# A change to a kernel

A Trainium2 kernel in Tile for eight cores. Each change is traced through the code before it is run; then its result is given, and at the end why.

## The inputs

From the reference program:

~~~python
kernel_name = 'mk_adj_ffn_d1_adj_512_3b07e3'
def setup_float32(seed: int = 0):
    np.random.seed(seed)
    _w = jnp.asarray
    def _rec_inputs():
        import jax
        import jax.numpy as jnp
        _gk = jax.random.key(0)
        x = -0.0005207 + 1.001 * jax.random.normal(jax.random.fold_in(_gk, 1), (4096, 512), jnp.float32)
        _w = (1.0 + jnp.arange(4096, dtype=jnp.float32)) ** -0.5
        _w = _w / _w.mean()
        _pij = jnp.clip(0.00390625 * _w[:, None] * _w[None, :], 0.0, 1.0)
        _a = jax.random.uniform(jax.random.fold_in(_gk, 2), (4096, 4096)) < _pij
        _af = _a.astype(jnp.float32)
        adj = _af
        return x, adj
    x, adj = _rec_inputs()
    def _L0_gnn_setup():
        import jax, jax.numpy as jnp
        import numpy as np
        N = 4096
        INPUT_DIM = 512
        KEY_DIM = 64
        OUT_DIM = 512
        N_HEADS = 8
        IDENTITY_BIAS = 0.01
        MASK_VAL = 1e+16
        def _xavier(key, shape, gain=np.sqrt(2.0)):
            std = gain * np.sqrt(2.0 / (shape[-2] + shape[-1]))
            return jax.random.normal(key, shape, dtype=jnp.float32) * np.float32(std)
        key = jax.random.key(0)
        kx, ka, kk, kq, kv, ko = jax.random.split(key, 6)
        node_matrix = jax.random.normal(kx, (N, INPUT_DIM), dtype=jnp.float32)
        adjacency_matrix = jax.random.bernoulli(ka, 0.01, (N, N)).astype(jnp.float32)
        Wks = _xavier(kk, (N_HEADS, INPUT_DIM, KEY_DIM))
        Wqs = _xavier(kq, (N_HEADS, INPUT_DIM, KEY_DIM))
        Wvs = _xavier(kv, (N_HEADS, INPUT_DIM, KEY_DIM))
        Wo = _xavier(ko, (N_HEADS, KEY_DIM, OUT_DIM))
        return {'node_matrix': node_matrix, 'adjacency_matrix': adjacency_matrix, 'Wks': Wks, 'Wqs': Wqs, 'Wvs': Wvs, 'Wo': Wo}
    _L0_gnn_all = _L0_gnn_setup()
    _L0_gnn_in = {k: v for k, v in _L0_gnn_all.items() if k in ('Wks', 'Wqs', 'Wvs', 'Wo', )}
    del _L0_gnn_all
    def _L0_ffn_setup():
        import jax, jax.numpy as jnp
        import numpy as np
        B, T, D = (4, 2048, 512)
        E, H, K = (8, 512, 2)
        key = jax.random.key(0)
        ks = jax.random.split(key, 8)
        s_in = 1.0 / np.sqrt(D)
        s_h = 1.0 / np.sqrt(H)
        return {'x': jax.random.normal(ks[0], (B, T, D), dtype=jnp.float32), 'Wg': jax.random.uniform(ks[1], (D, E), jnp.float32, -s_in, s_in), 'bg': jax.random.uniform(ks[2], (E,), jnp.float32, -s_in, s_in), 'W1': jax.random.uniform(ks[3], (E, D, H), jnp.float32, -s_in, s_in), 'b1': jax.random.uniform(ks[4], (E, H), jnp.float32, -s_in, s_in), 'W2': jax.random.uniform(ks[5], (E, H, H), jnp.float32, -s_h, s_h), 'b2': jax.random.uniform(ks[6], (E, H), jnp.float32, -s_h, s_h)}
    _L0_ffn_all = _L0_ffn_setup()
    _L0_ffn_in = {k: v for k, v in _L0_ffn_all.items() if k in ('Wg', 'bg', 'W1', 'b1', 'W2', 'b2', )}
    del _L0_ffn_all
    return {
        "x": x,
        "adj": adj,
        "L0_gnn_Wks": _L0_gnn_in["Wks"],
        "L0_gnn_Wqs": _L0_gnn_in["Wqs"],
        "L0_gnn_Wvs": _L0_gnn_in["Wvs"],
        "L0_gnn_Wo": _L0_gnn_in["Wo"],
        "L0_ffn_Wg": _L0_ffn_in["Wg"],
        "L0_ffn_bg": _L0_ffn_in["bg"],
        "L0_ffn_W1": _L0_ffn_in["W1"],
        "L0_ffn_b1": _L0_ffn_in["b1"],
        "L0_ffn_W2": _L0_ffn_in["W2"],
        "L0_ffn_b2": _L0_ffn_in["b2"],
    }
def setup_inputs():
    return {k: jnp.asarray(v).astype(jnp.bfloat16) for k, v in setup_float32(0).items()}
~~~

## The kernel

This version passes the check below.

~~~python
import math
import concourse.bass as bass
from concourse import mybir
BF = mybir.dt.bfloat16
F32 = mybir.dt.float32
AF = mybir.ActivationFunctionType
OP = mybir.AluOpType
AX = mybir.AxisListType
RANKS = ("core_a", "core_b", "hbm")
N, D, H, KD, E = 4096, 512, 8, 64, 8
NT = N // 8
P = 128
NC = NT // P
NP = H // 2
KT = D // P
VW = KD + 1
KVW = NT + NC * 2 * VW
LN_EPS = 1e-5
DIAG = math.exp(0.01)
EXP_SET = "natural_log_exp_and_others"
def input_shard_spec():
    return {"x": (RANKS, None), "adj": (RANKS, None)}
def kernel(tc, ins, outs):
    nc = tc.nc
    x, adj = ins["x"], ins["adj"]
    out = outs[0]
    groups = [list(range(8))]
    pid = nc.vector.partition_id()
    with (
        tc.tile_pool(name="const", bufs=1) as cst,
        tc.tile_pool(name="kv", bufs=1) as kvp,
        tc.tile_pool(name="adjn", bufs=1) as adjn,
        tc.tile_pool(name="adjt", bufs=2) as adjt,
        tc.tile_pool(name="pt", bufs=3) as ptp,
        tc.tile_pool(name="pm", bufs=4) as pmp,
        tc.tile_pool(name="wk", bufs=2) as wk,
        tc.tile_pool(name="wk1", bufs=1) as wk1,
        tc.tile_pool(name="dram", bufs=2, space=bass.MemoryType.DRAM) as drp,
        tc.tile_pool(name="sc", bufs=2, space=bass.MemoryType.PSUM) as scp,
        tc.tile_pool(name="pv", bufs=1, space=bass.MemoryType.PSUM) as pvp,
        tc.tile_pool(name="ms", bufs=2, space=bass.MemoryType.PSUM) as msp,
    ):
        nc.scalar.preload_act_table_set(EXP_SET)
        xs = cst.tile([P, NC, D], BF, name="xs")
        nc.sync.dma_start(out=xs[:], in_=x[:, :].rearrange("(t p) d -> p t d", p=P))
        wpool_cm = tc.tile_pool(name="wqkv", bufs=1)
        wp = wpool_cm.__enter__()
        wts = {}
        for nm in ("Wks", "Wqs", "Wvs"):
            w = wp.tile([P, KT, H, KD], BF, name=nm)
            src = ins["L0_gnn_" + nm]
            for k in range(KT):
                nc.sync.dma_start(
                    out=w[:, k], in_=src[:, k * P:(k + 1) * P, :].rearrange("h p c -> p h c")
                )
            wts[nm] = w
        adj_nat = []
        def load_adj(c):
            t = adjn.tile([P, N], BF, name="adj_nat")
            nc.sync.dma_start(out=t[:], in_=adj[c * P:(c + 1) * P, :])
            return t
        adj_nat.append(load_adj(0))
        ident = cst.tile([P, P], BF, name="ident")
        nc.vector.memset(ident[:], 1.0)
        nc.gpsimd.affine_select(
            out=ident[:], in_=ident[:], compare_op=OP.is_equal, fill=0.0, base=0,
            pattern=[[-1, P]], channel_multiplier=1,
        )
        eyeb = cst.tile([P, P], BF, name="eyeb")
        nc.vector.tensor_scalar_mul(eyeb[:], ident[:], DIAG)
        eps = cst.tile([P, 1], F32, name="eps")
        nc.vector.memset(eps[:], LN_EPS)
        sel = cst.tile([P, E, P], BF, name="sel")
        nc.vector.memset(sel[:], 1.0)
        nc.gpsimd.affine_select(
            out=sel[:], in_=sel[:], compare_op=OP.is_equal, fill=0.0, base=0,
            pattern=[[-1, E], [0, P]], channel_multiplier=1,
        )
        def layernorm(dst, src):
            st = wk.tile([P, 6], F32, name="ln_st")
            nc.vector.bn_stats(st[:], src)
            mv = wk.tile([P, 2], F32, name="ln_mv")
            nc.vector.bn_aggr(mv[:], st[:])
            lnv = wk.tile([P, 1], F32, name="ln_lv")
            nc.scalar.activation(lnv[:], mv[:, 1:2], AF.Ln, bias=eps[:])
            rstd = wk.tile([P, 1], F32, name="ln_rs")
            nc.scalar.activation(rstd[:], lnv[:], AF.Exp, scale=-0.5)
            nc.vector.tensor_scalar(dst, src, mv[:, 0:1], rstd[:], op0=OP.subtract, op1=OP.mult)
        xnT = wp.tile([P, KT, NT], BF, name="xnT")
        for t in range(NC):
            xn = wk.tile([P, D], BF, name="xn")
            layernorm(xn[:], xs[:, t, :])
            tp = scp.tile([P, KT, P], BF, name="sc")
            for k in range(KT):
                nc.tensor.transpose(tp[:, k, :], xn[:, k * P:(k + 1) * P], ident[:])
            nc.vector.tensor_copy(xnT[:, :, t * P:(t + 1) * P], tp[:])
        qT = cst.tile([P, NP, NT], BF, name="qT")
        kv_all = [kvp.tile([P, 8, KVW], BF, name=f"kv_all{p}") for p in range(NP)]
        kv_mine = [wp.tile([P, KVW], BF, name=f"kv_mine{p}") for p in range(NP)]
        for p in range(NP):
            nc.gpsimd.memset(kv_mine[p][:, NT:], 1.0)
        with tc.collective(
            replica_groups=groups, shared_outs=[t[:] for t in kv_all], sems=NP
        ) as cc:
            for p in range(NP):
                ps = scp.tile([P, NT], F32, name="sc")
                for k in range(KT):
                    nc.tensor.matmul(ps[:], wts["Wks"][:, k, 2 * p:2 * p + 2, :], xnT[:, k, :],
                                     start=k == 0, stop=k == KT - 1)
                nc.vector.tensor_copy(kv_mine[p][:, :NT], ps[:])
                ps = scp.tile([P, NC, 2, KD], F32, name="sc")
                for t in range(NC):
                    for k in range(KT):
                        nc.tensor.matmul(ps[:, t], xnT[:, k, t * P:(t + 1) * P],
                                         wts["Wvs"][:, k, 2 * p:2 * p + 2, :],
                                         start=k == 0, stop=k == KT - 1)
                nc.scalar.copy(
                    kv_mine[p][:, NT:].rearrange("p (t h v) -> p t h v", t=NC, h=2)[:, :, :, :KD],
                    ps[:],
                )
                cc.remote_dma_broadcast_einops(
                    kv_all[p][:], kv_mine[p][:], remote_sem=cc.sems[p], repeat="R p f -> S p R f"
                )
                ps = scp.tile([P, NT], F32, name="sc")
                for k in range(KT):
                    nc.tensor.matmul(ps[:], wts["Wqs"][:, k, 2 * p:2 * p + 2, :], xnT[:, k, :],
                                     start=k == 0, stop=k == KT - 1)
                nc.scalar.mul(qT[:, p, :], ps[:], KD ** -0.5)
            for p in range(NP):
                cc.wait_inc(cc.sems[p], 16, acquire=[kv_all[p][:]])
        def transpose_adj(c):
            an = adj_nat[c]
            off = pid * NT + c * P
            nc.vector.tensor_max(an[:, bass.ds(off, P)], an[:, bass.ds(off, P)], eyeb[:])
            at = adjt.tile([P, N // P, P], BF, name="adj_T")
            adj_T[c] = at
            for b in range(4):
                tp = msp.tile([P, 8, P], BF, name="ms")
                for j in range(8):
                    kt = b * 8 + j
                    nc.tensor.transpose(tp[:, j, :], an[:, kt * P:(kt + 1) * P], ident[:])
                nc.vector.tensor_copy(at[:, b * 8:(b + 1) * 8, :], tp[:])
                yield
        adj_T = [None] * NC
        for _ in transpose_adj(0):
            pass
        wpool_cm.__exit__(None, None, None)
        moe_cm = tc.tile_pool(name="moe", bufs=1, reuse_waits="tile")
        moe = moe_cm.__enter__()
        b1T = moe.tile([P, E, KT], BF, name="b1T")
        nc.sync.dma_start(out=b1T[:], in_=ins["L0_ffn_b1"][:, :].rearrange("e (m p) -> p e m", p=P))
        wg = moe.tile([P, KT, E], BF, name="wg")
        nc.sync.dma_start(out=wg[:], in_=ins["L0_ffn_Wg"][:, :].rearrange("(k p) e -> p k e", p=P))
        bg = moe.tile([P, E], BF, name="bg")
        nc.sync.dma_start(out=bg[:], in_=ins["L0_ffn_bg"][None, :].to_broadcast([P, E]))
        b2 = moe.tile([P, D], BF, name="b2")
        nc.vector.memset(b2[:], 0.0)
        nc.sync.dma_start(out=b2[:E, :], in_=ins["L0_ffn_b2"][:, :])
        wo = moe.tile([P, KT, D], BF, name="wo")
        nc.sync.dma_start(
            out=wo[:], in_=ins["L0_gnn_Wo"][:, :, :].rearrange("h k o -> (h k) o").rearrange(
                "(k p) o -> p k o", p=P)
        )
        adj_nat.append(load_adj(1))
        w1 = [moe.tile([P, KT, D], BF, name=f"w1_{e}") for e in range(E)]
        w2 = [moe.tile([P, KT, D], BF, name=f"w2_{e}") for e in range(E)]
        for e in range(E):
            nc.sync.dma_start(out=w1[e][:], in_=ins["L0_ffn_W1"][e].rearrange("(k p) o -> p k o", p=P))
        for e in range(E):
            nc.sync.dma_start(out=w2[e][:], in_=ins["L0_ffn_W2"][e].rearrange("(k p) o -> p k o", p=P))
        def attention(c, o_bf, fill):
            for p in range(NP):
                pv = [pvp.tile([P, 2 * VW], F32, name=f"pv{i}") for i in range(2)]
                kv = kv_all[p]
                for g in range(8):
                    s = scp.tile([P, 2, NT], F32, name="sc")
                    for j in range(NC):
                        for h in range(2):
                            nc.tensor.matmul(
                                s[:, h, j * P:(j + 1) * P],
                                kv[h * KD:(h + 1) * KD, g, j * P:(j + 1) * P],
                                qT[h * KD:(h + 1) * KD, p, c * P:(c + 1) * P],
                                start=True, stop=True,
                            )
                    pt = ptp.tile([P, 2, NT], BF, name="pt")
                    nc.scalar.activation(pt[:], s[:], AF.Exp)
                    pm = pmp.tile([P, 2, NT], BF, name="pm")
                    msk = adj_T[c][:, g * NC:(g + 1) * NC, :].rearrange("p a b -> p (a b)")
                    eng = nc.gpsimd if g % 4 == 1 else nc.vector
                    eng.tensor_tensor(pm[:], pt[:], msk[:, None, :].to_broadcast([P, 2, NT]),
                                      op=OP.mult)
                    for j in range(NC):
                        for h in range(2):
                            v0 = NT + (j * 2 + h) * VW
                            for f in range(2):
                                nc.tensor.matmul(
                                    pv[f][:, h * VW:(h + 1) * VW],
                                    pm[f * KD:(f + 1) * KD, h, j * P:(j + 1) * P],
                                    kv[f * KD:(f + 1) * KD, g, v0:v0 + VW],
                                    start=g == 0 and j == 0 and h == 0,
                                    stop=g == 7 and j == NC - 1 and h == 1,
                                    skip_group_check=True,
                                )
                    next(fill, None)
                oa = wk.tile([P, 2, VW], F32, name="oa")
                nc.vector.tensor_copy(oa[:], pv[0][:].rearrange("p (h v) -> p h v", h=2))
                ob = wk.tile([P, 2, VW], F32, name="ob")
                nc.vector.tensor_tensor(ob[:], oa[:], pv[1][:].rearrange("p (h v) -> p h v", h=2),
                                        op=OP.add)
                rc = wk.tile([P, 2, 1], F32, name="rc")
                nc.vector.reciprocal(rc[:], ob[:, :, KD:])
                for h in range(2):
                    nc.vector.tensor_scalar_mul(
                        o_bf[:, (2 * p + h) * KD:(2 * p + h + 1) * KD], ob[:, h, :KD], rc[:, h, :])
        def post(c, o_bf):
            last = c == NC - 1
            tp = msp.tile([P, KT, P], BF, name="ms")
            for k in range(KT):
                nc.tensor.transpose(tp[:, k, :], o_bf[:, k * P:(k + 1) * P], ident[:])
            oT = wk1.tile([P, KT, P], BF, name="oT")
            nc.vector.tensor_copy(oT[:], tp[:])
            yield
            ps = msp.tile([P, D], F32, name="ms")
            for k in range(KT):
                nc.tensor.matmul(ps[:], oT[:, k, :], wo[:, k, :], start=k == 0, stop=k == KT - 1)
            x1 = wk.tile([P, D], F32, name="x1")
            nc.vector.tensor_tensor(x1[:], ps[:], xs[:, c, :], op=OP.add)
            xn = wk1.tile([P, D], BF, name="xn2")
            layernorm(xn[:], x1[:])
            yield
            tp = msp.tile([P, KT, P], BF, name="ms")
            for k in range(KT):
                nc.tensor.transpose(tp[:, k, :], xn[:, k * P:(k + 1) * P], ident[:])
            xT = wk1.tile([P, KT, P], BF, name="xT2")
            nc.vector.tensor_copy(xT[:], tp[:])
            yield
            lg = msp.tile([P, E], F32, name="ms")
            for k in range(KT):
                nc.tensor.matmul(lg[:], xT[:, k, :], wg[:, k, :], start=k == 0, stop=k == KT - 1)
            lgs = wk1.tile([P, E], F32, name="lgs")
            nc.vector.tensor_tensor(lgs[:], lg[:], bg[:], op=OP.add)
            mx = wk1.tile([P, 8], F32, name="mx")
            nc.vector.max(mx[:], lgs[:])
            nm = wk1.tile([P, 1], F32, name="nm")
            nc.vector.tensor_scalar_mul(nm[:], mx[:, 0:1], -1.0)
            ge = wk1.tile([P, E], F32, name="ge")
            nc.scalar.activation(ge[:], lgs[:], AF.Exp, bias=nm[:])
            gm = wk1.tile([P, E], F32, name="gm")
            den = wk1.tile([P, 1], F32, name="den")
            nc.vector.scalar_tensor_tensor(gm[:], lgs[:], mx[:, 1:2], ge[:], op0=OP.is_ge,
                                           op1=OP.mult, accum_out=den[:])
            rd = wk1.tile([P, 1], F32, name="rd")
            nc.vector.reciprocal(rd[:], den[:])
            gp = wk1.tile([P, P], BF, name="gp")
            nc.gpsimd.memset(gp[:], 0.0)
            nc.vector.tensor_scalar_mul(gp[:, :E], gm[:], rd[:])
            gtp = msp.tile([P, P], BF, name="ms")
            nc.tensor.transpose(gtp[:], gp[:], ident[:])
            gT = wk1.tile([P, P], BF, name="gT")
            nc.vector.tensor_copy(gT[:], gtp[:])
            yield
            gbc = wk1.tile([P, E, P], BF, name="gbc")
            for b in range(2):
                gb = msp.tile([P, 4, P], F32, name="ms")
                for e in range(4):
                    nc.tensor.matmul(gb[:, e], sel[:, b * 4 + e, :], gT[:], start=True, stop=True)
                nc.vector.tensor_copy(gbc[:, b * 4:(b + 1) * 4, :], gb[:])
            yield
            hp = wk1.tile([P, E, KT, P], BF, name="hp")
            for e in range(E):
                ps = msp.tile([P, KT, P], F32, name="ms")
                for m in range(KT):
                    for k in range(KT):
                        nc.tensor.matmul(ps[:, m], w1[e][:, k, m * P:(m + 1) * P], xT[:, k, :],
                                         start=k == 0, stop=k == KT - 1)
                nc.vector.tensor_tensor(hp[:, e], ps[:],
                                        b1T[:, e, :, None].to_broadcast([P, KT, P]), op=OP.add)
                if last:
                    nc.scalar.activation(hp[:, e], hp[:, e], AF.Gelu)
                    nc.vector.tensor_tensor(hp[:, e], hp[:, e],
                                            gbc[:, e, None, :].to_broadcast([P, KT, P]), op=OP.mult)
                yield
            if not last:
                for b in range(2):
                    sl = slice(b * 4, (b + 1) * 4)
                    nc.scalar.activation(hp[:, sl], hp[:, sl], AF.Gelu)
                nc.scalar.preload_act_table_set(EXP_SET)
                for b in range(2):
                    sl = slice(b * 4, (b + 1) * 4)
                    nc.vector.tensor_tensor(hp[:, sl], hp[:, sl],
                                            gbc[:, sl, None, :].to_broadcast([P, 4, KT, P]), op=OP.mult)
            yield
            y = msp.tile([P, D], F32, name="ms")
            nc.tensor.matmul(y[:], gT[:], b2[:], start=True, stop=False)
            for e in range(E):
                for k in range(KT):
                    nc.tensor.matmul(y[:], hp[:, e, k, :], w2[e][:, k, :], start=False,
                                     stop=e == E - 1 and k == KT - 1)
                yield
            ot = wk1.tile([P, D], BF, name="ot")
            nc.vector.tensor_tensor(ot[:], y[:], x1[:], op=OP.add)
            oall = drp.tile([8, P, D], BF, name="oall")
            with tc.collective(replica_groups=groups, shared_outs=[oall[:]], sems=1) as cc:
                cc.remote_dma_broadcast_einops(oall[:], ot[:], remote_sem=cc.sems[0],
                                               repeat="R p f -> S R p f")
                cc.wait_inc(cc.sems[0], 16, acquire=[oall[:]])
            nc.sync.dma_start(
                out=out[:, :].rearrange("(r c p) d -> c r p d", r=8, c=NC)[c], in_=oall[:])
            yield
        def chain(*gens):
            for g_ in gens:
                yield from g_
        fill = chain(transpose_adj(1))
        for c in range(NC):
            if c >= 2:
                pass
            o_bf = wk.tile([P, D], BF, name="o_bf")
            attention(c, o_bf, fill)
            for _ in fill:
                pass
            if c + 2 < NC:
                adj_nat.append(load_adj(c + 2))
                fill = chain(post(c, o_bf), transpose_adj(c + 2))
            else:
                fill = post(c, o_bf)
        for _ in fill:
            pass
        moe_cm.__exit__(None, None, None)
~~~

## The check

Each version is built for the chip and then run in the instruction-level simulator with its race detector on. The run must end, and the outputs must be finite and agree with the reference within bounds. A version can fail by a data race, a semaphore race, a deadlock, NaN or inf, wrong values, a read of memory that it has not written, or a refusal by the build. The simulator fills memory that was never written with NaN and refuses most reads of bytes that still belong to an earlier tile. Tile gives a tile its slot at its first write; tiles of one tag take their slots in the order in which the code first writes them, while other ready work may be reordered; a deadlock over slots is found when the kernel is built. The race detector takes semaphore waits and drains, with what follows from them, as order. Queue order serves between TensorE's matmuls and transposes, except in the row-tile case below; on another engine it does not order a compute instruction's write after an earlier compute instruction's read, whatever the distance. It also counts as data races, when nothing orders them, two engines on one PSUM bank and 32-partition quadrant, reads included; two matmuls from different row tiles of one tiling mode into one bank and quadrant; and two Pool instructions in which different Q7 cores both read or both write the same 16 partitions, the cores being counted from each operand's start partition. A wait on an engine's compute instruction covers its earlier compute instructions. Most reads of SBUF or PSUM bytes last written under another tensor's name are refused, padding included.

## Change 1, to the kernel above

~~~diff
--- before.py
+++ after.py
@@ -17,6 +17,11 @@
 KVW = NT + NC * 2 * VW
 LN_EPS = 1e-5
 DIAG = math.exp(0.01)
+LAG = 4
+GROUPS = 8
+ORDERED = {
+    mybir.EngineType.PE, mybir.EngineType.Activation, mybir.EngineType.DVE, mybir.EngineType.Pool,
+}
 EXP_SET = "natural_log_exp_and_others"
 def input_shard_spec():
     return {"x": (RANKS, None), "adj": (RANKS, None)}
@@ -32,87 +37,116 @@
         tc.tile_pool(name="adjn", bufs=1) as adjn,
         tc.tile_pool(name="adjt", bufs=2) as adjt,
         tc.tile_pool(name="pt", bufs=3) as ptp,
-        tc.tile_pool(name="pm", bufs=4) as pmp,
+        tc.tile_pool(name="pm", bufs=LAG + 1) as pmp,
         tc.tile_pool(name="wk", bufs=2) as wk,
         tc.tile_pool(name="wk1", bufs=1) as wk1,
-        tc.tile_pool(name="dram", bufs=2, space=bass.MemoryType.DRAM) as drp,
         tc.tile_pool(name="sc", bufs=2, space=bass.MemoryType.PSUM) as scp,
         tc.tile_pool(name="pv", bufs=1, space=bass.MemoryType.PSUM) as pvp,
         tc.tile_pool(name="ms", bufs=2, space=bass.MemoryType.PSUM) as msp,
+        tc.manual_schedule(engines=ORDERED),
     ):
         nc.scalar.preload_act_table_set(EXP_SET)
         xs = cst.tile([P, NC, D], BF, name="xs")
-        nc.sync.dma_start(out=xs[:], in_=x[:, :].rearrange("(t p) d -> p t d", p=P))
+        for t in range(NC):
+            nc.sync.dma_start(out=xs[:, t, :], in_=x[t * P:(t + 1) * P, :])
         wpool_cm = tc.tile_pool(name="wqkv", bufs=1)
         wp = wpool_cm.__enter__()
+        an0 = adjn.tile([P, N], BF, name="adj_nat")
         wts = {}
-        for nm in ("Wks", "Wqs", "Wvs"):
-            w = wp.tile([P, KT, H, KD], BF, name=nm)
-            src = ins["L0_gnn_" + nm]
-            for k in range(KT):
-                nc.sync.dma_start(
-                    out=w[:, k], in_=src[:, k * P:(k + 1) * P, :].rearrange("h p c -> p h c")
-                )
-            wts[nm] = w
-        adj_nat = []
-        def load_adj(c):
-            t = adjn.tile([P, N], BF, name="adj_nat")
-            nc.sync.dma_start(out=t[:], in_=adj[c * P:(c + 1) * P, :])
-            return t
-        adj_nat.append(load_adj(0))
+        for p in range(NP):
+            for nm in ("Wks", "Wvs", "Wqs"):
+                w = wp.tile([P, KT, 2, KD], BF, name=f"{nm}{p}")
+                for h in range(2):
+                    nc.sync.dma_start(
+                        out=w[:, :, h, :],
+                        in_=ins["L0_gnn_" + nm][2 * p + h].rearrange("(k p) c -> p k c", p=P),
+                    )
+                wts[nm, p] = w
+            if p < 2:
+                sl = slice(p * N // 2, (p + 1) * N // 2)
+                nc.sync.dma_start(out=an0[:, sl], in_=adj[0:P, sl])
         ident = cst.tile([P, P], BF, name="ident")
         nc.vector.memset(ident[:], 1.0)
         nc.gpsimd.affine_select(
             out=ident[:], in_=ident[:], compare_op=OP.is_equal, fill=0.0, base=0,
             pattern=[[-1, P]], channel_multiplier=1,
         )
-        eyeb = cst.tile([P, P], BF, name="eyeb")
-        nc.vector.tensor_scalar_mul(eyeb[:], ident[:], DIAG)
         eps = cst.tile([P, 1], F32, name="eps")
         nc.vector.memset(eps[:], LN_EPS)
+        kv_mine = [wp.tile([P, KVW], BF, name=f"kv_mine{p}") for p in range(NP)]
+        for p in range(NP):
+            nc.gpsimd.memset(kv_mine[p][:, NT:], 1.0)
         sel = cst.tile([P, E, P], BF, name="sel")
-        nc.vector.memset(sel[:], 1.0)
+        nc.gpsimd.memset(sel[:], 1.0)
         nc.gpsimd.affine_select(
             out=sel[:], in_=sel[:], compare_op=OP.is_equal, fill=0.0, base=0,
             pattern=[[-1, E], [0, P]], channel_multiplier=1,
         )
-        def layernorm(dst, src):
+        eyeb = cst.tile([P, P], BF, name="eyeb")
+        nc.vector.tensor_scalar_mul(eyeb[:], ident[:], DIAG)
+        def ln_stats(src):
             st = wk.tile([P, 6], F32, name="ln_st")
             nc.vector.bn_stats(st[:], src)
             mv = wk.tile([P, 2], F32, name="ln_mv")
             nc.vector.bn_aggr(mv[:], st[:])
+            return mv
+        def ln_rstd(mv):
             lnv = wk.tile([P, 1], F32, name="ln_lv")
             nc.scalar.activation(lnv[:], mv[:, 1:2], AF.Ln, bias=eps[:])
             rstd = wk.tile([P, 1], F32, name="ln_rs")
             nc.scalar.activation(rstd[:], lnv[:], AF.Exp, scale=-0.5)
+            return rstd
+        def ln_apply(dst, src, mv, rstd):
             nc.vector.tensor_scalar(dst, src, mv[:, 0:1], rstd[:], op0=OP.subtract, op1=OP.mult)
         xnT = wp.tile([P, KT, NT], BF, name="xnT")
-        for t in range(NC):
-            xn = wk.tile([P, D], BF, name="xn")
-            layernorm(xn[:], xs[:, t, :])
+        stats = {}
+        def start_tile(t):
+            mv = ln_stats(xs[:, t, :])
+            stats[t] = (mv, ln_rstd(mv))
+        def finish_tile(t):
+            xn = wp.tile([P, D], BF, name=f"xn{t % 2}")
+            ln_apply(xn[:], xs[:, t, :], *stats[t])
             tp = scp.tile([P, KT, P], BF, name="sc")
             for k in range(KT):
                 nc.tensor.transpose(tp[:, k, :], xn[:, k * P:(k + 1) * P], ident[:])
-            nc.vector.tensor_copy(xnT[:, :, t * P:(t + 1) * P], tp[:])
+            nc.scalar.copy(xnT[:, :, t * P:(t + 1) * P], tp[:])
+        start_tile(0)
+        for t in range(1, NC):
+            start_tile(t)
+            finish_tile(t - 1)
+        finish_tile(NC - 1)
         qT = cst.tile([P, NP, NT], BF, name="qT")
         kv_all = [kvp.tile([P, 8, KVW], BF, name=f"kv_all{p}") for p in range(NP)]
-        kv_mine = [wp.tile([P, KVW], BF, name=f"kv_mine{p}") for p in range(NP)]
-        for p in range(NP):
-            nc.gpsimd.memset(kv_mine[p][:, NT:], 1.0)
+        adj_T = [None] * NC
+        def transpose_adj(c, an):
+            off = pid * NT + c * P
+            nc.vector.tensor_max(an[:, bass.ds(off, P)], an[:, bass.ds(off, P)], eyeb[:])
+            at = adjt.tile([P, N // P, P], BF, name="adj_T")
+            adj_T[c] = at
+            tp = None
+            for b in range(4):
+                prev = tp
+                tp = msp.tile([P, 8, P], BF, name="ms")
+                for j in range(8):
+                    kt = b * 8 + j
+                    nc.tensor.transpose(tp[:, j, :], an[:, kt * P:(kt + 1) * P], ident[:])
+                nc.vector.tensor_copy(at[:, b * 8:(b + 1) * 8, :], tp[:])
+                yield
         with tc.collective(
             replica_groups=groups, shared_outs=[t[:] for t in kv_all], sems=NP
         ) as cc:
+            ta = transpose_adj(0, an0)
             for p in range(NP):
                 ps = scp.tile([P, NT], F32, name="sc")
                 for k in range(KT):
-                    nc.tensor.matmul(ps[:], wts["Wks"][:, k, 2 * p:2 * p + 2, :], xnT[:, k, :],
+                    nc.tensor.matmul(ps[:], wts["Wks", p][:, k], xnT[:, k, :],
                                      start=k == 0, stop=k == KT - 1)
                 nc.vector.tensor_copy(kv_mine[p][:, :NT], ps[:])
                 ps = scp.tile([P, NC, 2, KD], F32, name="sc")
                 for t in range(NC):
                     for k in range(KT):
                         nc.tensor.matmul(ps[:, t], xnT[:, k, t * P:(t + 1) * P],
-                                         wts["Wvs"][:, k, 2 * p:2 * p + 2, :],
+                                         wts["Wvs", p][:, k],
                                          start=k == 0, stop=k == KT - 1)
                 nc.scalar.copy(
                     kv_mine[p][:, NT:].rearrange("p (t h v) -> p t h v", t=NC, h=2)[:, :, :, :KD],
@@ -123,85 +157,87 @@
                 )
                 ps = scp.tile([P, NT], F32, name="sc")
                 for k in range(KT):
-                    nc.tensor.matmul(ps[:], wts["Wqs"][:, k, 2 * p:2 * p + 2, :], xnT[:, k, :],
+                    nc.tensor.matmul(ps[:], wts["Wqs", p][:, k], xnT[:, k, :],
                                      start=k == 0, stop=k == KT - 1)
                 nc.scalar.mul(qT[:, p, :], ps[:], KD ** -0.5)
+                if p >= 1:
+                    next(ta, None)
+            for _ in ta:
+                pass
             for p in range(NP):
                 cc.wait_inc(cc.sems[p], 16, acquire=[kv_all[p][:]])
-        def transpose_adj(c):
-            an = adj_nat[c]
-            off = pid * NT + c * P
-            nc.vector.tensor_max(an[:, bass.ds(off, P)], an[:, bass.ds(off, P)], eyeb[:])
-            at = adjt.tile([P, N // P, P], BF, name="adj_T")
-            adj_T[c] = at
-            for b in range(4):
-                tp = msp.tile([P, 8, P], BF, name="ms")
-                for j in range(8):
-                    kt = b * 8 + j
-                    nc.tensor.transpose(tp[:, j, :], an[:, kt * P:(kt + 1) * P], ident[:])
-                nc.vector.tensor_copy(at[:, b * 8:(b + 1) * 8, :], tp[:])
-                yield
-        adj_T = [None] * NC
-        for _ in transpose_adj(0):
-            pass
         wpool_cm.__exit__(None, None, None)
         moe_cm = tc.tile_pool(name="moe", bufs=1, reuse_waits="tile")
         moe = moe_cm.__enter__()
-        b1T = moe.tile([P, E, KT], BF, name="b1T")
-        nc.sync.dma_start(out=b1T[:], in_=ins["L0_ffn_b1"][:, :].rearrange("e (m p) -> p e m", p=P))
+        def load_adj(c):
+            t = adjn.tile([P, N], BF, name="adj_nat")
+            nc.sync.dma_start(out=t[:], in_=adj[c * P:(c + 1) * P, :])
+            return t
+        b1n = moe.tile([E * KT, P], BF, name="b1n")
+        nc.sync.dma_start(out=b1n[:], in_=ins["L0_ffn_b1"][:, :].rearrange("e (m p) -> (e m) p", p=P))
+        an1 = load_adj(1)
+        wo = moe.tile([P, KT, D], BF, name="wo")
+        nc.sync.dma_start(
+            out=wo[:], in_=ins["L0_gnn_Wo"][:, :, :].rearrange("h k o -> (h k) o").rearrange(
+                "(k p) o -> p k o", p=P)
+        )
         wg = moe.tile([P, KT, E], BF, name="wg")
         nc.sync.dma_start(out=wg[:], in_=ins["L0_ffn_Wg"][:, :].rearrange("(k p) e -> p k e", p=P))
         bg = moe.tile([P, E], BF, name="bg")
         nc.sync.dma_start(out=bg[:], in_=ins["L0_ffn_bg"][None, :].to_broadcast([P, E]))
         b2 = moe.tile([P, D], BF, name="b2")
-        nc.vector.memset(b2[:], 0.0)
+        nc.gpsimd.memset(b2[:], 0.0)
         nc.sync.dma_start(out=b2[:E, :], in_=ins["L0_ffn_b2"][:, :])
-        wo = moe.tile([P, KT, D], BF, name="wo")
-        nc.sync.dma_start(
-            out=wo[:], in_=ins["L0_gnn_Wo"][:, :, :].rearrange("h k o -> (h k) o").rearrange(
-                "(k p) o -> p k o", p=P)
-        )
-        adj_nat.append(load_adj(1))
         w1 = [moe.tile([P, KT, D], BF, name=f"w1_{e}") for e in range(E)]
         w2 = [moe.tile([P, KT, D], BF, name=f"w2_{e}") for e in range(E)]
         for e in range(E):
             nc.sync.dma_start(out=w1[e][:], in_=ins["L0_ffn_W1"][e].rearrange("(k p) o -> p k o", p=P))
         for e in range(E):
             nc.sync.dma_start(out=w2[e][:], in_=ins["L0_ffn_W2"][e].rearrange("(k p) o -> p k o", p=P))
-        def attention(c, o_bf, fill):
-            for p in range(NP):
-                pv = [pvp.tile([P, 2 * VW], F32, name=f"pv{i}") for i in range(2)]
-                kv = kv_all[p]
-                for g in range(8):
-                    s = scp.tile([P, 2, NT], F32, name="sc")
-                    for j in range(NC):
-                        for h in range(2):
-                            nc.tensor.matmul(
-                                s[:, h, j * P:(j + 1) * P],
-                                kv[h * KD:(h + 1) * KD, g, j * P:(j + 1) * P],
-                                qT[h * KD:(h + 1) * KD, p, c * P:(c + 1) * P],
-                                start=True, stop=True,
-                            )
-                    pt = ptp.tile([P, 2, NT], BF, name="pt")
-                    nc.scalar.activation(pt[:], s[:], AF.Exp)
-                    pm = pmp.tile([P, 2, NT], BF, name="pm")
-                    msk = adj_T[c][:, g * NC:(g + 1) * NC, :].rearrange("p a b -> p (a b)")
-                    eng = nc.gpsimd if g % 4 == 1 else nc.vector
-                    eng.tensor_tensor(pm[:], pt[:], msk[:, None, :].to_broadcast([P, 2, NT]),
-                                      op=OP.mult)
-                    for j in range(NC):
-                        for h in range(2):
-                            v0 = NT + (j * 2 + h) * VW
-                            for f in range(2):
-                                nc.tensor.matmul(
-                                    pv[f][:, h * VW:(h + 1) * VW],
-                                    pm[f * KD:(f + 1) * KD, h, j * P:(j + 1) * P],
-                                    kv[f * KD:(f + 1) * KD, g, v0:v0 + VW],
-                                    start=g == 0 and j == 0 and h == 0,
-                                    stop=g == 7 and j == NC - 1 and h == 1,
-                                    skip_group_check=True,
-                                )
-                    next(fill, None)
+        b1T = moe.tile([P, E, KT], BF, name="b1T")
+        def bias_transpose():
+            tp = msp.tile([P, E * KT], BF, name="ms")
+            nc.tensor.transpose(tp[:], b1n[:], ident[:E * KT, :E * KT])
+            nc.vector.tensor_copy(b1T[:].rearrange("p e m -> p (e m)"), tp[:])
+            yield
+        def scores_exp_mask(c, p, g):
+            s = scp.tile([P, 2, NT], F32, name="sc")
+            for j in range(NC):
+                for h in range(2):
+                    nc.tensor.matmul(
+                        s[:, h, j * P:(j + 1) * P],
+                        kv_all[p][h * KD:(h + 1) * KD, g, j * P:(j + 1) * P],
+                        qT[h * KD:(h + 1) * KD, p, c * P:(c + 1) * P],
+                        start=True, stop=True,
+                    )
+            pt = ptp.tile([P, 2, NT], BF, name="pt")
+            nc.scalar.activation(pt[:], s[:], AF.Exp)
+            pm = pmp.tile([P, 2, NT], BF, name="pm")
+            msk = adj_T[c][:, g * NC:(g + 1) * NC, :].rearrange("p a b -> p (a b)")
+            eng = nc.gpsimd if g % 4 == 1 else nc.vector
+            eng.tensor_tensor(pm[:], pt[:], msk[:, None, :].to_broadcast([P, 2, NT]), op=OP.mult)
+            return pm
+        pvs = {}
+        o_bf = {}
+        def weighted_values(c, p, g, pm):
+            if g == 0:
+                pvs[c, p] = [pvp.tile([P, 2 * VW], F32, name=f"pv{i}") for i in range(2)]
+            pv = pvs[c, p]
+            for j in range(NC):
+                for h in range(2):
+                    v0 = NT + (j * 2 + h) * VW
+                    for f in range(2):
+                        nc.tensor.matmul(
+                            pv[f][:, h * VW:(h + 1) * VW],
+                            pm[f * KD:(f + 1) * KD, h, j * P:(j + 1) * P],
+                            kv_all[p][f * KD:(f + 1) * KD, g, v0:v0 + VW],
+                            start=g == 0 and j == 0 and h == 0,
+                            stop=g == GROUPS - 1 and j == NC - 1 and h == 1,
+                            skip_group_check=True,
+                        )
+            if g == GROUPS - 1:
+                if p == 0:
+                    o_bf[c] = wk.tile([P, D], BF, name="o_bf")
                 oa = wk.tile([P, 2, VW], F32, name="oa")
                 nc.vector.tensor_copy(oa[:], pv[0][:].rearrange("p (h v) -> p h v", h=2))
                 ob = wk.tile([P, 2, VW], F32, name="ob")
@@ -211,12 +247,13 @@
                 nc.vector.reciprocal(rc[:], ob[:, :, KD:])
                 for h in range(2):
                     nc.vector.tensor_scalar_mul(
-                        o_bf[:, (2 * p + h) * KD:(2 * p + h + 1) * KD], ob[:, h, :KD], rc[:, h, :])
-        def post(c, o_bf):
+                        o_bf[c][:, (2 * p + h) * KD:(2 * p + h + 1) * KD], ob[:, h, :KD], rc[:, h, :])
+        def post(c):
             last = c == NC - 1
+            ob = o_bf[c]
             tp = msp.tile([P, KT, P], BF, name="ms")
             for k in range(KT):
-                nc.tensor.transpose(tp[:, k, :], o_bf[:, k * P:(k + 1) * P], ident[:])
+                nc.tensor.transpose(tp[:, k, :], ob[:, k * P:(k + 1) * P], ident[:])
             oT = wk1.tile([P, KT, P], BF, name="oT")
             nc.vector.tensor_copy(oT[:], tp[:])
             yield
@@ -225,9 +262,16 @@
                 nc.tensor.matmul(ps[:], oT[:, k, :], wo[:, k, :], start=k == 0, stop=k == KT - 1)
             x1 = wk.tile([P, D], F32, name="x1")
             nc.vector.tensor_tensor(x1[:], ps[:], xs[:, c, :], op=OP.add)
+            mv = ln_stats(x1[:])
+            yield
+            if not last:
+                yield
+            rstd = ln_rstd(mv)
+            yield
             xn = wk1.tile([P, D], BF, name="xn2")
-            layernorm(xn[:], x1[:])
-            yield
+            ln_apply(xn[:], x1[:], mv, rstd)
+            if not last:
+                yield
             tp = msp.tile([P, KT, P], BF, name="ms")
             for k in range(KT):
                 nc.tensor.transpose(tp[:, k, :], xn[:, k * P:(k + 1) * P], ident[:])
@@ -243,8 +287,21 @@
             nc.vector.max(mx[:], lgs[:])
             nm = wk1.tile([P, 1], F32, name="nm")
             nc.vector.tensor_scalar_mul(nm[:], mx[:, 0:1], -1.0)
+            hp = wk1.tile([P, E, KT, P], BF, name="hp")
+            def layer1(e):
+                ps = msp.tile([P, KT, P], F32, name="ms")
+                for m in range(KT):
+                    for k in range(KT):
+                        nc.tensor.matmul(ps[:, m], w1[e][:, k, m * P:(m + 1) * P], xT[:, k, :],
+                                         start=k == 0, stop=k == KT - 1)
+                nc.vector.tensor_tensor(hp[:, e], ps[:],
+                                        b1T[:, e, :, None].to_broadcast([P, KT, P]), op=OP.add)
+            layer1(0)
+            yield
             ge = wk1.tile([P, E], F32, name="ge")
             nc.scalar.activation(ge[:], lgs[:], AF.Exp, bias=nm[:])
+            layer1(1)
+            yield
             gm = wk1.tile([P, E], F32, name="gm")
             den = wk1.tile([P, 1], F32, name="den")
             nc.vector.scalar_tensor_tensor(gm[:], lgs[:], mx[:, 1:2], ge[:], op0=OP.is_ge,
@@ -254,10 +311,16 @@
             gp = wk1.tile([P, P], BF, name="gp")
             nc.gpsimd.memset(gp[:], 0.0)
             nc.vector.tensor_scalar_mul(gp[:, :E], gm[:], rd[:])
+            if last:
+                for e in range(2):
+                    nc.scalar.activation(hp[:, e], hp[:, e], AF.Gelu)
+            layer1(2)
+            yield
             gtp = msp.tile([P, P], BF, name="ms")
             nc.tensor.transpose(gtp[:], gp[:], ident[:])
             gT = wk1.tile([P, P], BF, name="gT")
             nc.vector.tensor_copy(gT[:], gtp[:])
+            layer1(3)
             yield
             gbc = wk1.tile([P, E, P], BF, name="gbc")
             for b in range(2):
@@ -266,30 +329,28 @@
                     nc.tensor.matmul(gb[:, e], sel[:, b * 4 + e, :], gT[:], start=True, stop=True)
                 nc.vector.tensor_copy(gbc[:, b * 4:(b + 1) * 4, :], gb[:])
             yield
-            hp = wk1.tile([P, E, KT, P], BF, name="hp")
-            for e in range(E):
-                ps = msp.tile([P, KT, P], F32, name="ms")
-                for m in range(KT):
-                    for k in range(KT):
-                        nc.tensor.matmul(ps[:, m], w1[e][:, k, m * P:(m + 1) * P], xT[:, k, :],
-                                         start=k == 0, stop=k == KT - 1)
-                nc.vector.tensor_tensor(hp[:, e], ps[:],
-                                        b1T[:, e, :, None].to_broadcast([P, KT, P]), op=OP.add)
+            def gate(sl, n):
+                nc.vector.tensor_tensor(hp[:, sl], hp[:, sl],
+                                        gbc[:, sl, None, :].to_broadcast([P, n, KT, P]), op=OP.mult)
+            for e in range(4, E):
+                layer1(e)
                 if last:
-                    nc.scalar.activation(hp[:, e], hp[:, e], AF.Gelu)
-                    nc.vector.tensor_tensor(hp[:, e], hp[:, e],
-                                            gbc[:, e, None, :].to_broadcast([P, KT, P]), op=OP.mult)
+                    nc.scalar.activation(hp[:, e - 2], hp[:, e - 2], AF.Gelu)
+                    gate(slice(e - 4, e - 3), 1)
                 yield
             if not last:
                 for b in range(2):
                     sl = slice(b * 4, (b + 1) * 4)
                     nc.scalar.activation(hp[:, sl], hp[:, sl], AF.Gelu)
                 nc.scalar.preload_act_table_set(EXP_SET)
+                yield
                 for b in range(2):
-                    sl = slice(b * 4, (b + 1) * 4)
-                    nc.vector.tensor_tensor(hp[:, sl], hp[:, sl],
-                                            gbc[:, sl, None, :].to_broadcast([P, 4, KT, P]), op=OP.mult)
-            yield
+                    gate(slice(b * 4, (b + 1) * 4), 4)
+            else:
+                for e in range(E - 2, E):
+                    nc.scalar.activation(hp[:, e], hp[:, e], AF.Gelu)
+                for e in range(4, E):
+                    gate(slice(e, e + 1), 1)
             y = msp.tile([P, D], F32, name="ms")
             nc.tensor.matmul(y[:], gT[:], b2[:], start=True, stop=False)
             for e in range(E):
@@ -299,30 +360,47 @@
                 yield
             ot = wk1.tile([P, D], BF, name="ot")
             nc.vector.tensor_tensor(ot[:], y[:], x1[:], op=OP.add)
-            oall = drp.tile([8, P, D], BF, name="oall")
+            oall = adjn.tile([P, 8, D], BF, name="adj_nat")
             with tc.collective(replica_groups=groups, shared_outs=[oall[:]], sems=1) as cc:
                 cc.remote_dma_broadcast_einops(oall[:], ot[:], remote_sem=cc.sems[0],
-                                               repeat="R p f -> S R p f")
+                                               repeat="R p f -> S p R f")
                 cc.wait_inc(cc.sems[0], 16, acquire=[oall[:]])
             nc.sync.dma_start(
-                out=out[:, :].rearrange("(r c p) d -> c r p d", r=8, c=NC)[c], in_=oall[:])
+                out=out[:, :].rearrange("(r c p) d -> c p r d", r=8, c=NC)[c], in_=oall[:])
             yield
         def chain(*gens):
             for g_ in gens:
                 yield from g_
-        fill = chain(transpose_adj(1))
-        for c in range(NC):
-            if c >= 2:
+        def fills(c):
+            if c == 0:
+                yield from bias_transpose()
+                yield from transpose_adj(1, an1)
+                return
+            if c + 1 < NC:
+                an = load_adj(c + 1)
+            yield from post(c - 1)
+            if c + 1 < NC:
+                yield from transpose_adj(c + 1, an)
+        steps = [(c, p, g) for c in range(NC) for p in range(NP) for g in range(GROUPS)]
+        pms = {}
+        per = NP * GROUPS
+        fill = None
+        for i in range(len(steps) + LAG):
+            if i < len(steps):
+                pms[i] = scores_exp_mask(*steps[i])
+            if i >= LAG and i % per == LAG and i < len(steps):
                 pass
-            o_bf = wk.tile([P, D], BF, name="o_bf")
-            attention(c, o_bf, fill)
-            for _ in fill:
-                pass
-            if c + 2 < NC:
-                adj_nat.append(load_adj(c + 2))
-                fill = chain(post(c, o_bf), transpose_adj(c + 2))
-            else:
-                fill = post(c, o_bf)
+            if fill is not None:
+                next(fill, None)
+            if i >= LAG:
+                weighted_values(*steps[i - LAG], pms.pop(i - LAG))
+            if i < len(steps) and i % per == LAG - 1:
+                if fill is not None:
+                    for _ in fill:
+                        pass
+                fill = fills(i // per)
         for _ in fill:
             pass
+        for _ in post(NC - 1):
+            pass
         moe_cm.__exit__(None, None, None)
~~~

### Trace

1. The diff, in order.
 - Constants `LAG = 4`, `GROUPS`, `ORDERED`. `pm` goes from 4 to `LAG + 1` = 5 slots, the DRAM pool goes, and `tc.manual_schedule(engines=ORDERED)` covers PE, Activation, DVE and Pool.
 - `xs` is loaded in four DMAs. Weights become twelve `[P, KT, 2, KD]` tiles. `an0` (tag `adj_nat`) is loaded in halves.
 - Some memsets move to Pool. Layernorm is split in three. `xn` becomes `xn0`/`xn1` in `wp`.
 - `transpose_adj(0, an0)` runs inside the K/V collective.
 - `b1n` plus a PE transpose yields `b1T`.
 - Attention becomes `scores_exp_mask` and, four steps later, `weighted_values`. `post` has new yields.
 - `oall` moves from DRAM to `adjn.tile([P, 8, D], BF, name="adj_nat")`.
 - `fills(c)` loads adjacency block c+1, runs `post(c - 1)`, then transposes that block.

2. Space is near the limit, so bytes per partition, tiles rounded up to 32.
 - cst 4096+256+256+32+2048+4096 = 10784; kv 4×16512 = 66048.
 - adjn 8192; adjt 16384; pt 6144; pm 10240.
 - wk 2×(4×32+2048+1024+544+544+32) = 8640.
 - wk1 4096+7×32+512+2048+8192 = 15072.
 - moe 65536+4096+64+32+1024+64+256 = 71072.
 The sum is 212576. The Trainium skill's SBUF page gives about 208 KiB usable, which is 212992. It fits, with a few hundred bytes to spare. `wqkv` is about 26 KiB and shares the place of `moe`. PSUM: `sc` 2×2 banks, `pv` 2, `ms` 2, so eight.

3. Weights: `w[:, :, h, :]` holds `[p, k, c]` for head 2p+h. `wts["Wks", p][:, k]` is `[P, 2, KD]`, 128 columns, the same as the old slice. Both adjacency halves (p = 0, 1) cover columns 0..4095 of `an0`.

4. Do the layernorm tiles outlive two slots? `start_tile(0)`, `start_tile(1)`, `finish_tile(0)`, `start_tile(2)`: at most two `ln_mv`/`ln_rs` are alive, and the third first write follows the `ln_apply` of tile 0 in DVE order. Closed by `finish_tile(t - 1)`.

5. `b1T`: row e·4+m of `b1n` carries p along its columns. The transpose of `[32, 128]` with `ident[:32, :32]` gives `[128, 32]`, and the copy into `"p e m -> p (e m)"` matches. The DMA fills all 32 partitions before the transpose. The transpose runs at i = 4, before `post` reads `b1T`.

6. PSUM row tiles: in scores, row tile h writes `s[:, h, ...]`, and 512 fp32 fill one bank, so the two row tiles have different banks. In the values product, `pv[f]` is one tile per row tile. The first matmul in each `pv` bank has `start`; head 1 finds clear bits and overwrites. The order of groups per `pv` is unchanged.

7. Timing of `fills`. At i = 3, 35, 67, 99 a new generator is installed, after `weighted_values` has finished step 32c−1, so `o_bf[c-1]` is complete. For c = 1 the first `next` is at i = 36, and resumption n is at i = 35+n. Yields of `post(0)`: oT 1, stats 2, spare 3, rstd 4, xn 5, xT2 6, layer1(0) 7, layer1(1) 8, layer1(2) 9, layer1(3) 10, gbc 11, e = 4..7 12–15, Gelu 16, y 17–24, `oall` 25. So `oall` is at i = 60 and the batches of `transpose_adj(2)` at i = 61..64.

8. Does step 64 (c = 2, g = 0) read `adj_T[2]` too early? Its mask reads kt 0..3, copied by batch 0 at i = 61. g = 2 reads batch 1 (i = 62, used at 66), and g = 6 reads batch 3 (i = 64, used at 70). Each write precedes its read in the code. The slot of `adj_T[0]` was last read by step 31.

9. Slots of `adj_nat`, where `bufs=1`. In `fills(1)` the code writes `an = load_adj(c + 1)` (block 2), then `oall` in `post(0)`, and only afterwards come the readers of block 2: `nc.tensor.transpose(tp[:, j, :], an[:, ...])`. Tag order gives the slot to block 2 first. Thus `oall` needs block 2 released, and that release needs batch 3 at i = 64, which the code places after the exchange. In the passing code `oall` lay in DRAM and had no such dependence.

10. Is this only a delay, or a cycle? The lines do not name the engine that starts `remote_dma_broadcast_einops`. The Trainium skill's GPSIMD page says that engine can issue a collective's trigger, which suggests Pool but does not prove it. Suppose Pool, which `ORDERED` keeps in code order. Then the exchange at i = 60 stands on Pool ahead of the mask of step 61, because g = 61 % 8 = 5 and `g % 4 == 1` selects `nc.gpsimd`.

11. Following that case:
 - Step 61's `pm` is not first written while Pool stands at the exchange.
 - `pm` tiles are first written in code order, so the DVE mask of step 62 cannot take its slot.
 - DVE is ordered, and the copy of batch 1 (i = 62) is behind that mask.
 - `ms` has two slots. Batch 0 was copied at i = 61, batch 1 holds one slot, batch 2 takes the other, and batch 3 needs batch 1's slot.
 - Batch 3 therefore never runs, block 2 is never released, `oall` has no slot, and the exchange cannot start.
 The chain closes on itself: exchange → release of block 2 → batch 3 → copy of batch 1 → mask 62 → mask 61 → exchange.

12. Does anything break it? `weighted_values` does not: at i = 64 it takes step 60, whose mask precedes the exchange. `LAG` keeps PE clear of step 61 until i = 65, so the cycle hangs on the tag order of `pm`, not on the values product. SP is outside `ORDERED`; were the broadcast and its wait issued there, Pool would run mask 61, the transposes would finish and `oall` would get its slot. `fills(2)` repeats the pattern; `fills(3)` loads nothing.

13. The adjacency transpose inside the first collective: `ta` uses `msp`, and its readers of `an0` precede `load_adj(1)` in code. `wait_inc` comes after the `ta` loop and feeds none of its instructions. No cycle arises.

14. Weighing: arithmetic, shapes, PSUM and space hold. The one serious place is `oall` sharing a single slot with a block that is loaded before it and read after it, under a fixed engine order. That gives a slot deadlock when the kernel is built if the exchange stands on Pool, which is the likelier reading, though the issuing line is not printed. A deadlock is forecast, with a pass as the alternative.

Verdict before the run: it deadlocks (chance of passing: 39 in 100).

### Result

The version deadlocked.

~~~text
concourse.bass_interp.DeadlockException: Deadlock detected!
Tile adj_nat_2553 (needed by I-2554, InstRemoteDMABroadcastHostgenTriggerAnt from kernel.py::364) is waiting for a slot of tag 'adj_nat' (without tag= or offset=, a tile's tag is its name) of pool 'adjn' (bufs=1); all of that tag's slots are held by adj_nat_1569.
Tile ms_2709 (needed by I-2710, InstMatmult from kernel.py::132) is waiting for a slot of tag 'ms' (without tag= or offset=, a tile's tag is its name) of pool 'ms' (bufs=2); all of that tag's slots are held by ms_2631, ms_2670.
Tile pt_2705 (needed by I-2706, InstActivation from kernel.py::214) is waiting for a slot of tag 'pt' (without tag= or offset=, a tile's tag is its name) of pool 'pt' (bufs=3); all of that tag's slots are held by pt_2586, pt_2627, pt_2666.
If the tiles on a line above must be live at the same time, raise bufs= for their tag or give some of them another tag.
Core 0, ins I-2555, InstRegisterAlu from kernel.py::364 deadlocked waiting for instruction I-2554, InstRemoteDMABroadcastHostgenTriggerAnt from kernel.py::364 to start in instruction I-2555
Core 0, ins I-2556, InstRemoteDMABroadcastHostgenTriggerAnt from kernel.py::365 deadlocked waiting for instruction I-2554, InstRemoteDMABroadcastHostgenTriggerAnt from kernel.py::364 to complete in instruction I-2556
Core 0, ins I-2556, InstRemoteDMABroadcastHostgenTriggerAnt from kernel.py::365 deadlocked waiting for instruction I-2555, InstRegisterAlu from kernel.py::364 to start in instruction I-2556
Core 0, ins I-2557, InstRemoteWaitInc from kernel.py::367 deadlocked waiting for instruction I-2556, InstRemoteDMABroadcastHostgenTriggerAnt from kernel.py::365 to complete in instruction I-2557
Core 0, ins I-2557, InstRemoteWaitInc from kernel.py::367 deadlocked waiting for instruction I-2554, InstRemoteDMABroadcastHostgenTriggerAnt from kernel.py::364 to start in instruction I-2557
[cut]
~~~

## Trying a fix

Steps 9 to 11 found this fault. adj_nat_2553 is `oall` and adj_nat_1569 block 2; ms_2709 is batch 3, while ms_2631 and ms_2670 are batches 1 and 2. A repair must put `oall` before the next block in tag order, which keeps it in SBUF.

~~~diff
--- before.py
+++ after.py
@@ -377,8 +377,7 @@
                 yield from transpose_adj(1, an1)
                 return
+            yield from post(c - 1)
             if c + 1 < NC:
                 an = load_adj(c + 1)
-            yield from post(c - 1)
-            if c + 1 < NC:
                 yield from transpose_adj(c + 1, an)
         steps = [(c, p, g) for c in range(NC) for p in range(NP) for g in range(GROUPS)]
~~~

`oall` now needs only the previous block, whose transposes precede it in code. The load of the next block waits for the output DMA, and neither needs anything placed after the exchange. Batches stay at i = 61 to 64, so `adj_T[2]` is written before its readers, and space is unchanged. The remaining risk is a race or semaphore fault in reusing one SBUF slot for remote writes, which the deadlock may have hidden. A pass is likely. Chance of passing: 84 in 100.

The patched version passed the check.

The pass confirms that loading the next block after `post(c - 1)` cures the fault, in `fills(2)` too; the engine of the trigger stays unshown, and nothing ran on a chip. The early load beside `post` is given up. "must" is too strong: earlier transposes of block 2 would also serve. "neither needs anything placed after the exchange" is false: the load waits for the output DMA, placed there. "only the previous block" fails for `post(3)`, which needs the preceding `oall` released.

## Why change 1 failed

The slot rules together with the fixed engine order decide this: tiles of one tag are first written in code order, and with `bufs=1` the second waits until the first has had its last use, here by its last reader. That reader must therefore not depend on the second tile. Before the change `oall` lay in the DRAM pool, so the exchange needed no `adj_nat` slot, and no `manual_schedule` kept the masks, copies and transposes in code order behind a waiting trigger.

On a chip. The build stops while the instructions are being ordered, so no program exists and nothing reaches a chip.

The trace in hindsight. The forecast was right, and steps 9 to 11 decided it. The three held `pt` slots are not in step 11, but they follow from it, since masks 61, 62 and 63 have not read them.

Step 4 holds but leaves out a link. `ln_rs` is first written by `nc.scalar.activation`, not by DVE; that activation reads `lnv`, which is computed from the same tile's `ln_mv`, and the `bn_aggr` that writes the third `ln_mv` follows the `ln_apply` of tile 0 in DVE order.

Recounted and right: 212576 bytes, `oall` at i = 60, batches at 61 to 64. The patched version keeps these numbers.

Step 10 supposed that the trigger is on Pool. The message prints no engine, but the held `pt` tiles fit that supposition and not step 12's alternative of SP. Step 12 is wrong to speak of the wait as issued on an engine: by default `cc.wait_inc` only declares the coming count and holds no engine, so it is the trigger that the message names first (I-2554, from line 364, which opens the collective), unable to start without a slot for `oall`, that can hold Pool.

To carry over. When a tile joins a single-slot tag under a fixed engine order, list that tag's first writes and last reads in code order, and check that the holder's last reader does not wait for the newcomer's first write by any chain, for example through data, through a slot, through the code order of another tag's first writes or through the order of an engine that the newcomer blocks. A last reader that stands later in the code is harmless where no such chain leads to it.
